# A change to a kernel

A Trainium2 kernel in raw Bass. Each change is traced through the code before it is run; then its result is given, and at the end why.

## The inputs

The reference program's inputs, by name, type and shape:

~~~text
L0_attn_a_x: float32 [4, 512, 128]
L0_attn_a_W: float32 [400, 128]
L0_attn_b_Wi: float32 [128, 128]
L0_attn_b_Wf: float32 [128, 128]
L0_attn_b_Wg: float32 [128, 128]
L0_attn_b_conv_i: float32 [128, 4]
L0_attn_b_conv_f: float32 [128, 4]
L0_attn_b_g_norm_weight: float32 [128]
L0_attn_b_Wo: float32 [128, 128]
L0_ffn_gate_w: float32 [8, 128]
L0_ffn_expert_bias: float32 [8]
L0_ffn_w1: float32 [8, 128, 352]
L0_ffn_w2: float32 [8, 352, 128]
L0_ffn_w3: float32 [8, 128, 352]
~~~

## The kernel

This version passes the check below. Parts that the changes do not touch are left out, as marked.

~~~python
from contextlib import ExitStack
import concourse.bass as bass
from concourse import mybir
F32 = mybir.dt.float32
BF16 = mybir.dt.bfloat16
I32 = mybir.dt.int32
U32 = mybir.dt.uint32
ALU = mybir.AluOpType
ACT = mybir.ActivationFunctionType
AX = mybir.AxisListType
ADD, SUB, MUL = ALU.add, ALU.subtract, ALU.mult
P = 128
B, T, C = 4, 512, 128
NT = B * T // P
TB = T // P
H, HS = 16, 8
VW = HS + 1
GH = 4
NG = H // GH
GROUPS = B * NG
NE, HID = 8, 352
# ... lines 22 to 27 left out
ROWS, OUTS = 12, 8
LN_EPS = 1e-5
LOG_EPS = 1e-7
# ... lines 31 to 50 left out
def build(nc, x, W, Wi, Wf, Wg, conv_i, conv_f, gnw, Wo, gate_w, ebias, w1, w2, w3, out):
# ... lines 52 to 54 left out
    parts_d = nc.dram_tensor("parts", [2, 2, H, 5, HS, T], BF16, kind="Internal").ap()
    gates_d = nc.dram_tensor("gates", [B, 2, 3, H, T], BF16, kind="Internal").ap()
    yr_d = [nc.dram_tensor(f"token_out{m}", [(HT * TOPK + JOBS) * P, C], F32, kind="Internal").ap() for m in range(4)]
    with ExitStack() as ctx:
        def sb(name, shape, dt=F32):
            return ctx.enter_context(nc.sbuf_tensor(name, shape, dt))
        def sem(name):
            return ctx.enter_context(nc.semaphore(name))
        ps = ctx.enter_context(nc.psum_tensor("ps", [P, 8, 512], F32))
        ident = sb("ident", [P, P])
        identb = sb("identb", [P, P], BF16)
        tri = sb("tri", [P, P])
        ones = sb("ones", [P, P])
# ... lines 68 to 81 left out
        WT = sb("WT", [P, 3 * C + H])
# ... lines 83 to 93 left out
        s_const = sem("s_const")
        s_x = [sem(f"s_x{b}") for b in range(B)]
# ... lines 96 to 100 left out
        s_var = sem("s_var")
        s_std = sem("s_std")
# ... lines 103 to 108 left out
        own = {"dve": (nc.vector, s_dve), "act": (nc.scalar, s_act), "pool": (nc.gpsimd, s_pool)}
        def link(ins, who="dve"):
            count[who] += 1
            engine, done = own[who]
            ins.then_inc(done, 1)
            engine.wait_ge(done, count[who])
# ... lines 115 to 117 left out
        def norm_number(n, b):
            return b if n == 0 else B + NORMS.index((n, b))
# ... lines 120 to 141 left out
        def norm_moments(n, b):
# ... lines 143 to 146 left out
            if by_scalar(n, b):
                link(v.tensor_scalar(mneg[:, batch(b)], mv[:, batch(b), 0], -1.0, None, MUL))
            v.tensor_scalar(lnv[:, batch(b)], mv[:, batch(b), 1], LN_EPS, None, ADD).then_inc(s_var, 1)
        def norm_root(n, b):
# ... lines 151 to 153 left out
            if by_scalar(n, b):
                link(ins, who="pool")
                ins = g.tensor_tensor(shift[:, batch(b)], mneg[:, batch(b)], lnr[:, batch(b)], MUL)
            ins.then_inc(s_std, 1)
        def norm_apply(n, b):
# ... lines 159 to 161 left out
            v.wait_ge(s_std, norm_turn(n, b))
            for i in range(TB * b, TB * b + TB):
                v.tensor_scalar(xh[:, i, :], xt[:, i, :], mv[:, i, 0:1], lnr[:, i:i + 1], SUB, MUL).then_inc(s_norm, 1)
        def norm_scalar(b, k):
            a = nc.scalar
            a.wait_ge(s_xTp, norm_number(0, b) + 1)
            a.wait_ge(s_std, norm_turn(1, b))
            for i in range(TB * b + 2 * k, TB * b + 2 * k + 2):
                a.activation(xh[:, i, :], xt[:, i, :], ACT.Identity, bias=shift[:, i:i + 1], scale=lnr[:, i:i + 1]).then_inc(s_nact, 1)
        def turn_tensor(n, b, bank):
# ... lines 172 to 176 left out
            for k in range(TB):
                ins = pe.transpose(ps[:, bank, P * k:P * k + P], xh[:, TB * b + k, :], ident[:, :])
# ... lines 179 to 201 left out
        first = sb("first", [P, NE])
# ... lines 203 to 219 left out
        room = sb("room", [P, (2 * B + B) * T])
        qk = room[:, 0:2 * B * T].rearrange("p (n b t) -> p n b t", n=2, b=B)
        gk = room[0:3 * H, 2 * B * T:3 * B * T].bitcast(BF16).rearrange("r (b n t) -> r b n t", b=B, n=2)
        w13 = room[:, 0:NE * 2 * HID].rearrange("p (e m h) -> p e m h", e=NE, m=2)
        room2 = sb("room2", [P, 2 * 3 * T])
        part = room2[:, :].bitcast(BF16).rearrange("p (a n k t) -> p a n k t", a=2, n=2, k=3)
        rest = sb("rest", [P, 2, T])
        inlane = rest[:, :, :].rearrange("p n t -> p (n t)").bitcast(BF16).rearrange("p (r l) -> p r l", r=TOPK * HT)
        tiled = sb("tiled", [P, ROWS * C])
        rows = tiled[:, :].rearrange("p (n c) -> p n c", n=ROWS)
        def gate_keys(G, r):
            own, n = slice(96, 102), T // 2
            if G % 2 == 0:
                return tiled[own, 4 * C + n * r:4 * C + n * r + n].bitcast(BF16)
            free = xh[own, 3 * TB:4 * TB, :].rearrange("p i c -> p (i c)")
            return (free[:, 0:n], free[:, n:2 * n], WT[own, 0:n], keys[own, :])[r].bitcast(BF16)
# ... lines 236 to 244 stand in the diff
            g.memset(keys[96:99, :].bitcast(BF16), 1.0).then_inc(s_ones, 1)
            g.wait_ge(s_ones, 2)
        w2s = room2[:, 0:NE * len(HC) * C].rearrange("p (e k c) -> p e k c", e=NE, k=len(HC))
        att = ctx.enter_context(ExitStack())
        def asb(name, shape, dt=F32):
            return att.enter_context(nc.sbuf_tensor(name, shape, dt))
        keys = asb("keys", [P, T // 2])
        QS = asb("QS", [102, 2, 8, T], BF16)
        KS = asb("KS", [102, 2, 8, T], BF16)
# ... lines 254 to 259 stand in the diff
        z = asb("z", [P, NT, H])
        az = asb("az", [P, NT, H])
        lg = asb("lg", [P, NT, H])
        Gt = asb("Gt", [P, B, TB, H])
        Ct = asb("Ct", [P, B, TB, H])
        dec = asb("dec", [P, B, NOFF, H])
        rowf = asb("rowf", [P, B, TB, H])
        vp = asb("vp", [P, 2, NOFF, H, VW])
        A = asb("A", [P, 3, 1024])
        Wrows = A[:, 0, 0:3 * C].rearrange("p (n c) -> p n c", n=3)
# ... lines 270 to 277 stand in the diff
        s_wT = sem("s_wT")
        s_wTc = sem("s_wTc")
        s_qkp = sem("s_qkp")
# ... lines 281 to 287 left out
        s_dif = sem("s_dif")
        s_exp = sem("s_exp")
        s_gTp = sem("s_gTp")
# ... lines 291 to 296 stand in the diff
        s_gpart = sem("s_gpart")
        s_vp = sem("s_vp")
        s_store = sem("s_store")
        s_gstore = sem("s_gstore")
        s_early = sem("s_early")
        s_ones = sem("s_ones")
# ... lines 303 to 306 left out
        s_zb = sem("s_zb")
# ... lines 308 to 315 left out
        s_Od = sem("s_Od")
        s_OT = sem("s_OT")
        s_Y = sem("s_Y")
# ... lines 319 to 324 stand in the diff
            return slice(TB * GATE_UNITS[u][0], TB * (GATE_UNITS[u][-1] + 1))
        def unit_of(b):
            return 0 if b == 0 else 1
        NCONST = 17
        PARTS = 9
        STORES = 16 * 8
        def proj_sync():
            sp = nc.sync
            for b in range(B):
                sp.dma_start(xt[:, TB * b:TB * b + TB, :], x_rows[:, TB * b:TB * b + TB, :]).then_inc(s_x[b], 16)
                if b == 0:
                    sp.dma_start(Wrows[:, :, :], W[0:3 * C, :].rearrange("(n p) c -> p n c", p=P)).then_inc(s_w, 16)
                    sp.dma_start(Wgr[:, :], W[3 * C:3 * C + H, :]).then_inc(s_w, 16)
                    sp.dma_start(gwr[:, :], gate_w).then_inc(s_w, 16)
            sp.dma_start(ebt[:, :], ebias.partition_broadcast(P)).then_inc(s_eb, 16)
        def fill_sync():
            sp = nc.sync
            sp.wait_ge(s_const, 4)
# ... lines 343 to 349 left out
        def keys_sync(G):
            sp, b = nc.sync, G // NG
# ... lines 352 to 355 left out
            for r in range(GH):
                sp.dma_start(gate_keys(G, r)[3:6], gates_d[b, 1, :, GH * (G % NG) + r, :]).then_inc(s_keys[G % 2], 16)
# ... lines 358 to 362 left out
        def store_sync(b, which):
            for k in range((3, 5)[which]):
                nc.sync.dma_start(parts_d[b % 2, which, :, k, :, :], part[:, b % 2, which, k % 3, :]).then_inc(s_store, 16)
        def rows_of_sync(b, slot, which, first, n, done):
            sp = nc.sync
            src = parts_d[b % 2, which, first:first + n]
            at = first % 8
            for k in range(3):
                to = (QS, KS)[which][24 * k:24 * k + 24, slot, at:at + n, :]
                pieces = src[:, 0:3] if which == 0 else src[:, k:k + 3]
                sp.dma_start(to, pieces.rearrange("h k d t -> (k d) h t")).then_inc(done, 16)
        def first_stack_sync():
            sp = nc.sync
            sp.wait_ge(s_part, 4)
# ... lines 377 to 379 left out
            sp.wait_ge(s_part, PARTS)
# ... lines 381 to 389 left out
        def stack_sync(n):
            sp, b, half, slot = nc.sync, n // 2, n % 2, n % 2
            if half == 0:
                sp.wait_ge(s_part, PARTS * (b + 1))
# ... lines 394 to 412 left out
        def const_pool():
# ... lines 414 to 416 left out
            def triangle(t, op, fill, base, pattern, cm):
                g.affine_select(out=t[:], in_=t[:], compare_op=op, fill=fill, base=base,
                                pattern=pattern, channel_multiplier=cm).then_inc(s_const, 1)
            part1(ident, 0.0)
            triangle(ident, ALU.not_equal, 1.0, 0, [[-1, P]], 1)
            part1(tri, 1.0)
            triangle(tri, ALU.is_ge, 0.0, 0, [[1, P]], -1)
            g.memset(zeros[:, :], 0.0).then_inc(s_const, 1)
            g.memset(onesb[:, :], 1.0).then_inc(s_const, 1)
            g.memset(ones[:, :], 1.0).then_inc(s_const, 1)
            g.memset(va[:, :, :, HS:VW], 1.0).then_inc(s_const, 1)
            link(g.memset(mhalf[:, :], -0.5), who="pool")
            norm_root(0, 0)
            part1(identb, 0.0)
            triangle(identb, ALU.not_equal, 1.0, 0, [[-1, P]], 1)
            part1(negmask, 0.0)
# ... lines 433 to 439 stand in the diff
            g.iota(iom8[:, :], [[1, NE]], base=-8, channel_multiplier=0, allow_small_or_imprecise_dtypes=True).then_inc(s_const, 1)
            g.iota(iojob[:, :], [[1, JOBS]], base=0, channel_multiplier=0, allow_small_or_imprecise_dtypes=True).then_inc(s_const, 1)
            g.iota(io128[:, :], [[P, HT]], base=0, channel_multiplier=0, allow_small_or_imprecise_dtypes=True).then_inc(s_const, 1)
            g.iota(iolane[:, :], [[1, P]], base=0, channel_multiplier=0, allow_small_or_imprecise_dtypes=True).then_inc(s_const, 1)
            g.iota(idhi[:, :], [[1, 1]], base=HT * TOPK, channel_multiplier=HT * TOPK, allow_small_or_imprecise_dtypes=True).then_inc(s_const, 1)
            g.iota(idpad[:, :], [[P, JOBS]], base=HT * TOPK * (P + 1), channel_multiplier=1, allow_small_or_imprecise_dtypes=True).then_inc(s_const, 1)
# ... lines 446 to 460 stand in the diff
            pe.wait_ge(s_w, 48)
            for n in range(3):
                pe.transpose(ps[:, 7, P * n:P * n + P], Wrows[:, n, :], ident[:, :])
            pe.transpose(ps[:, 7, 3 * P:3 * P + H], Wgr[:, :], ident[0:H, 0:H])
            pe.transpose(ps[:, 7, 3 * P + H:3 * P + H + NE], gwr[:, :], ident[0:NE, 0:NE]).then_inc(s_wT, 1)
        def turn_first_tensor(b):
            if b >= 2:
                nc.tensor.wait_ge(s_xT, b - 1)
            turn_tensor(0, b, b % 2)
        def proj_tensor(b):
            pe = nc.tensor
            pe.wait_ge(s_xT, b + 1)
            if b == 0:
                pe.wait_ge(s_wTc, 2)
            for at, n in enumerate((1, 0)):
                if b:
                    pe.wait_ge(s_qk, 2 * b - 1 + at)
                pe.matmul(ps[:, 2 + n, :], WT[:, C * n:C * n + C], xT[:, T * b:T * b + T],
                          start=True, stop=True).then_inc(s_qkp, 1)
            if b:
                pe.wait_ge(s_vz, b)
            for t in range(TB):
                i = TB * b + t
                ins = pe.matmul(ps[:, 4 + t // 2, 256 * (t % 2):256 * (t % 2) + C + H], xT[:, P * i:P * i + P],
                                WT[:, 2 * C:3 * C + H], start=True, stop=True)
            ins.then_inc(s_vzp, 1)
        def gate_sums_tensor(u):
            pe = nc.tensor
            pe.wait_ge(s_lg, u + 1)
            pe.wait_ge(s_const, 5)
            if u:
                pe.wait_ge(s_gt, 1)
            t, n = unit_tiles(u), TB * H * len(GATE_UNITS[u])
# ... lines 494 to 512 stand in the diff
                a.wait_ge(s_wT, 1)
                a.activation(WT[:, :], ps[:, 7, 0:3 * C + H], ACT.Copy).then_inc(s_wTc, 1)
                a.activation(gwT[:, :], ps[:, 7, 3 * C + H:3 * C + H + NE], ACT.Copy).then_inc(s_wTc, 1)
            turn_scalar(0, b, b % 2)
            for at, n in enumerate((1, 0)):
                a.wait_ge(s_qkp, 2 * b + at + 1)
                a.activation(qk[:, n, b, :], ps[:, 2 + n, :], ACT.Copy).then_inc(s_qk, 1)
            a.wait_ge(s_vzp, b + 1)
            src = ps[:, 4:6, :].rearrange("p k (n c) -> p (k n) c", n=2)
            a.activation(z[:, batch(b), :], src[:, :, C:C + H], ACT.Copy).then_inc(s_z, 1)
        def values_scalar(b):
            a = nc.scalar
            a.wait_ge(s_const, 6)
            for k in range(2):
                i = TB * b + 2 * k
                src = ps[:, 4 + k, :].rearrange("p (n c) -> p n c", n=2)[:, :, 0:C]
                ins = a.activation(va[:, i:i + 2, :, 0:HS], src.rearrange("p n (h d) -> p n h d", h=H), ACT.Copy)
            ins.then_inc(s_vz, 1)
        def gates_scalar(u):
            a = nc.scalar
            t = unit_tiles(u)
            a.wait_ge(s_z, GATE_UNITS[u][-1] + 1)
            link(a.activation(az[:, t], z[:, t], ACT.Abs), who="act")
            link(a.activation(az[:, t], az[:, t], ACT.Exp, scale=-1.0), who="act")
            a.activation(az[:, t], az[:, t], ACT.Ln, bias=1.0).then_inc(s_l, 1)
        def decays_scalar(u):
            a = nc.scalar
            bs = unit_batches(u)
# ... lines 541 to 552 stand in the diff
            link(v.tensor_copy(Ct[:, bs, 1, :], whole[:, :, 0]))
            for i in range(2, TB):
# ... lines 555 to 560 stand in the diff
            parts = G3[:, 0:nb]
            link(v.tensor_copy(parts[:, :, :, 0, :], Gt[:, bs]))
            link(v.tensor_tensor(left, Gt[:, bs], parts[:, :, :, 0, :], SUB))
            link(v.tensor_copy(parts[:, :, :, 1, :], left))
            v.tensor_tensor(parts[:, :, :, 2, :], left, parts[:, :, :, 1, :], SUB).then_inc(s_g3, 1)
        def gate_differences_vector(u):
            v = nc.vector
            bs, nb = unit_batches(u), len(GATE_UNITS[u])
            n = 0
            for i in range(1, TB):
                v.tensor_tensor(dec[:, bs, n:n + i, :], bc(Ct[:, bs, i:i + 1, :], [P, nb, i, H]), Gt[:, bs, 0:i, :], SUB)
                n += i
            v.tensor_tensor(rowf[:, bs, 1:TB, :], Gt[:, bs, 1:TB, :], Ct[:, bs, 1:TB, :], SUB).then_inc(s_dif, 1)
        def gate_rows_vector(b):
            v = nc.vector
            v.wait_ge(s_gTp, b + 1)
            v.tensor_copy(gk[:, b, 0, :], ps[0:3 * H, 7, :]).then_inc(s_gT, 1)
            v.wait_ge(s_gT, b + 1)
            v.tensor_scalar(gk[:, b, 1, :], gk[:, b, 0, :], -1.0, None, MUL).then_inc(s_gpart, 1)
        def bound_vector(b, at):
            v = nc.vector
# ... lines 582 to 608 stand in the diff
            v.tensor_tensor(pt[:, n, 2, :], rest[:, n, :], pt[:, n, 1, :], SUB).then_inc(s_part, 1)
        def parts_vector(b, step):
            v = nc.vector
            pt = part[:, b % 2]
            done = PARTS * b
            n = (step - 1) % 2
            if step == 0:
                if b >= 2:
                    v.wait_ge(s_store, STORES * (b - 1))
                v.tensor_scalar(qk[:, 0, b, :], qk[:, 0, b, :], fs[:, b:b + 1], None, MUL).then_inc(s_part, 1)
            elif step <= 2:
                v.wait_ge(s_part, done + 1)
                v.tensor_copy(pt[:, n, 0, :], qk[:, n, b, :]).then_inc(s_part, 1)
            elif step <= 4:
                v.wait_ge(s_part, done + 3)
                v.tensor_tensor(rest[:, n, :], qk[:, n, b, :], pt[:, n, 0, :], SUB).then_inc(s_part, 1)
            elif step <= 6:
                v.wait_ge(s_part, done + 5)
                v.tensor_copy(pt[:, n, 1, :], rest[:, n, :]).then_inc(s_part, 1)
            else:
                v.wait_ge(s_part, done + 7)
                v.tensor_tensor(pt[:, n, 2, :], rest[:, n, :], pt[:, n, 1, :], SUB).then_inc(s_part, 1)
        def parts_scalar(b, step):
            a = nc.scalar
            n, k = (step - 1) % 2, step // 5
            a.wait_ge(s_part, PARTS * b + (5 if k else 1))
            a.activation(part[:, b % 2, n, k, :], rest[:, n, :] if k else qk[:, n, b, :], ACT.Copy).then_inc(s_part, 1)
        def decayed_pool(b, n):
            g = nc.gpsimd
            if n == 0:
                g.wait_ge(s_exp, 2 * unit_of(b) + 2)
                g.wait_ge(s_vz, b + 1)
                if b >= 2:
                    g.wait_ge(s_pv, 2 * NG * (b - 1))
            j = OFF[n][1]
            g.tensor_tensor(vp[:, b % 2, n, :, :], va[:, TB * b + j, :, :],
                            bc(dec[:, b, n, :].unsqueeze(2), [P, H, VW]), MUL).then_inc(s_vp, 1)
        AT_OFF, AT_DIA = PAIRS + 3, PAIRS + 4
        AT_TAKE_OFF, AT_TAKE_DIA = PAIRS + 2, PAIRS + 3
# ... lines 648 to 656 stand in the diff
                stage(G)
        def heads_of(p):
            return [PLAN[u][1] for u in (2 * p, 2 * p + 1) if PLAN[u][0] == "diag"]
        X_TAKEN, X_ENDS = range(35, 40), 55
# ... lines 661 to 667 stand in the diff
        def diff_before(hh):
            return max((h for h in range(hh) if diff_banks[h] == diff_banks[hh]), default=-1)
        def scores_tensor(G, p):
            pe = nc.tensor
            b, g = divmod(G, NG)
# ... lines 673 to 699 left out
                    block(0, 256, r, 1, 2 * P)
                    ins = block(256, 256, r + 1, 1, 2 * P)
            ins.then_inc(s_S, 1)
# ... lines 703 to 709 stand in the diff
                    pe.wait_ge(s_xT, norm_number(1, 0) + 1)
                h = 4 * half + r
                dst = ps[:, diff_banks[hh], :]
# ... lines 713 to 715 left out
                pe.matmul(dst, identb[:, :], negmask[:, :, :].rearrange("p j t -> p (j t)"), start=False, stop=True,
                          skip_group_check=True).then_inc(s_D, 1)
        def off_sums_tensor(G):
            pe = nc.tensor
            b, g = divmod(G, NG)
            if G == 0:
                pe.wait_ge(s_zb, 2)
# ... lines 723 to 726 left out
            for n, (i, j) in enumerate(OFF):
                for r in range(GH):
                    u, col = block_at(r, i, j)
                    ins = pe.matmul(ps[32 * r:32 * r + VW, BK_OFF, P * i:P * i + P], vp[:, b % 2, n, GH * g + r, :],
                                    PP[:, G % 2, u, col:col + P], start=(n == 0), stop=False, skip_group_check=True)
            ins.then_inc(s_pv, 1)
        def diagonal_sums_tensor(G):
            pe = nc.tensor
            b, g = divmod(G, NG)
# ... lines 736 to 738 left out
            for j in range(TB):
                for r in range(GH):
                    u, col = block_at(r, j, j)
                    ins = pe.matmul(ps[32 * r:32 * r + VW, BK_DIA, P * j:P * j + P], va[:, TB * b + j, GH * g + r, :],
                                    PP[:, G % 2, u, col:col + P], start=(j == 0), stop=False, skip_group_check=True)
            ins.then_inc(s_pv, 1)
        def turn_sums_tensor(G, part2):
            pe = nc.tensor
            pe.wait_ge(s_Od if part2 else s_Oo, G + 1)
            bank = BK_DIA if part2 else BK_OFF
            for k in range(4) if part2 else range(3):
                ins = pe.transpose(ps[:, bank, P * k:P * k + P], OT[:, (3 if part2 else 0) + k, :], ident[:, :])
            ins.then_inc(s_OT, 1)
        def heads_tensor():
            pe = nc.tensor
            pe.wait_ge(s_vz, B)
            pe.wait_ge(s_fill, 64)
            pe.wait_ge(s_const, 8)
            for U in range(LAST):
                if U < PAIRS * GROUPS:
                    scores_tensor(*divmod(U, PAIRS))
                at(U, AT_OFF, off_sums_tensor)
# ... lines 761 to 766 stand in the diff
        def heads_vector():
            v = nc.vector
            for U in range(LAST):
# ... lines 770 to 773 left out
                    bank = BK_S + 2 * (U % 2)
                    v.tensor_scalar(A[:, U % 3, :].bitcast(I32), ps[:, bank:bank + 2, :].rearrange("p k t -> p (k t)").bitcast(I32),
                                    0x7fffffff, None, ALU.bitwise_and).then_inc(s_A, 1)
# ... lines 777 to 791 stand in the diff
                prepare_heads_vector(U)
                if U in TAIL:
                    job_vector(TAIL.index(U))
        def combine_vector(G, part2):
            v = nc.vector
            b, g = divmod(G, NG)
            v.wait_ge(s_OT, 2 * G + 1 + part2)
            turned = ps[:, BK_DIA if part2 else BK_OFF, :].rearrange("p (k r c) -> p k r c", r=GH, c=32)[:, :, :, 0:VW]
            hs = slice(GH * g, GH * g + GH)
            if not part2:
                v.tensor_tensor(tmp[:], turned[:, 0:3], bc(rowf[:, b, 1:TB, hs].unsqueeze(3), [P, 3, GH, VW]), MUL).then_inc(s_Y, 1)
# ... lines 803 to 807 left out
            if g == NG - 1 and b == B - 1:
                for n in range(3):
                    normal_vector(b, n)
        def normal_vector(b, n):
# ... lines 812 to 814 left out
            if n == 1:
                link(v.tensor_tensor(YS[:, :, :, 0:HS], YS[:, :, :, 0:HS], bc(rn[:, :, :].unsqueeze(3), [P, TB, H, HS]), MUL))
            if n == 2:
                xb = xt[:, TB * b:TB * b + TB, :].rearrange("p t (h d) -> p t h d", h=H)
                v.tensor_tensor(xb, xb, YS[:, :, :, 0:HS], ADD).then_inc(s_xa, 1)
                v.wait_ge(s_xa, b + 1)
        def square_scalar(G, p):
            a = nc.scalar
# ... lines 823 to 829 stand in the diff
                         bias=feps[:, G // NG:G // NG + 1]).then_inc(s_Q, 1)
        def gate_scalar(G, r):
            a = nc.scalar
            hh = GH * G + r
            a.wait_ge(s_D, hh + 1)
            if hh >= 4:
                a.wait_ge(s_PD, hh - 3)
            a.activation(E[:, hh % 4, :], ps[:, diff_banks[hh], :], ACT.Exp).then_inc(s_E, 1)
        def take_sums_scalar(G, diagonal):
# ... lines 839 to 842 left out
            if diagonal:
                a.activation(OT[:, 3:7, :].rearrange("p k t -> p (k t)"), ps[:, BK_DIA, :], ACT.Copy).then_inc(s_Od, 1)
            else:
                a.activation(OT[:, 0:3, :].rearrange("p k t -> p (k t)"), ps[:, BK_OFF, P:512], ACT.Copy).then_inc(s_Oo, 1)
        def heads_scalar():
            a = nc.scalar
            for U in range(LAST):
                prepare_heads_scalar(U, True)
                if U < PAIRS * GROUPS:
                    G, p = divmod(U, PAIRS)
                    for r in heads_of(p):
# ... lines 854 to 860 stand in the diff
                prepare_heads_scalar(U, False)
                if U in TAIL:
                    job_scalar(TAIL.index(U))
        def heads_pool():
            g = nc.gpsimd
            for G in range(GROUPS):
                for r in range(GH):
                    u = PLAN.index(("diag", r))
                    hh = GH * G + r
                    g.wait_ge(s_E, hh + 1)
                    g.wait_ge(s_Q, PAIRS * G + u // 2 + 1)
# ... lines 872 to 879 stand in the diff
        att.close()
        turned = sb("turned", [P, 2, 4, P])
        silu = sb("silu", [P, 2, HID])
# ... lines 883 to 898 left out
        msq = sb("msq", [P, B, TB])
        rms = sb("rms", [P, B, TB])
# ... lines 901 to 945 left out
        BK_A, BK_B, BK_R, BK_Y, BK_F, BK_I, BK_X = 0, 1, 3, 4, 5, 6, 7
        TAIL = [81, 83, 85, 87]
        IN_HEADS = {'sums0': 31, 'moments0': 32, 'apply0': (34, 35), 'turn0': 37, 'sums1': 51, 'moments1': 52, 'apply1': (54, 55),
                    'turn1': 57, 'logits': 58,
                    'softmax': 59, 'exp': 60, 'top': 61, 'first': 62, 'second': 63, 'ranks': 64, 'weigh': 64, 'scale0': 65,
# ... lines 951 to 954 left out
        IN_FIRST = {'stats': 4, 'apply': 5, 'turn': 6, 'logits': 7, 'softmax': 8, 'exp': 8, 'top': 9, 'first': 10, 'second': 11,
                    'ranks': 12, 'weigh': 12, 'scale': (12, 13), 'slots': 13, 'spread': 14, 'lanes': (15, 16), 'number': 17,
                    'ids': 17, 'experts': 18, 'taps': 19}
        def later(first, scale):
            at = {'add x': (0, 1), 'stats x': (1, 2), 'apply x': (2, 3), 'turn x': (3, 4), 'project': (4, 6), 'taps': (4, 6),
# ... lines 960 to 962 left out
                  'logits': 15, 'softmax': 15, 'exp': 15, 'top': 16, 'first': 16, 'second': 17, 'ranks': 18, 'weigh': 17,
                  'scale': scale, 'slots': 18, 'spread': 19, 'lanes': (19, 20), 'number': 20, 'ids': 20, 'experts': 20,
                  'root x': (-2, -1), 'rms': (6, 8), 'root y': (8, 10)}
            return {k: tuple(n + first for n in slots) if type(slots) is tuple else slots + first for k, slots in at.items()}
# ... lines 967 to 993 left out
        def weights_sync():
            sp = nc.sync
            sp.wait_ge(s_part, PARTS * B)
            sp.wait_ge(s_store, STORES * B)
            sp.dma_start(w13[:, :, 0, 0:HID], w1.rearrange("e c h -> c e h")).then_inc(s_ww, 16)
            sp.dma_start(w13[:, :, 1, 0:HID], w3.rearrange("e c h -> c e h")).then_inc(s_ww, 16)
            for k, (h0, hw) in enumerate(HC):
# ... lines 1001 to 1026 left out
        def prepare_scalar(m, stage):
# ... lines 1028 to 1031 left out
            if stage == "high":
                a.wait_ge(s_eq, m + 1)
                a.activation(injobid[:, :, 0, :], injob[:], ACT.Copy, scale=idhi[:, 0:1]).then_inc(s_in, 1)
        def scale_scalar(m, part2):
# ... lines 1036 to 1038 left out
            for i in range(TB * part2, TB * part2 + TB):
                for k in range(TOPK):
                    ins = a.activation(xs[:, i, k, :], xh[:, HT * hf + i, :], ACT.Copy, scale=wts[:, k, i:i + 1])
            ins.then_inc(s_scaled, 1)
        def prepare_vector(m, stage):
# ... lines 1044 to 1047 left out
            def both(ap):
# ... lines 1049 to 1051 left out
            if stage == "softmax":
                v.wait_ge(s_lgp, m + 1)
                if m == 0:
                    v.wait_ge(s_eb, 16)
                    v.wait_ge(s_const, NCONST)
                lgt = ps[:, BK_X, 0:64].rearrange("p (t e) -> p t e", e=NE)
                link(v.tensor_reduce(m1[:, :], lgt, AX.X, ALU.max))
                v.tensor_tensor(L8[:], lgt, e8(m1[:, :]), SUB).then_inc(s_rd, 1)
            if stage == "top":
                v.wait_ge(s_re, m + 1)
                link(v.tensor_reduce(m1[:, :], L8[:], AX.X, ADD))
                link(v.reciprocal(m1[:, :], m1[:, :]))
                link(v.tensor_tensor(L8[:], L8[:], e8(m1[:, :]), MUL))
                link(v.tensor_tensor(V8[:], L8[:], bc(ebt[:, :].unsqueeze(1), [P, HT, NE]), ADD))
            for k in range(TOPK):
                if stage != ("first", "second")[k]:
                    continue
                link(v.tensor_reduce(m1[:, :], V8[:], AX.X, ALU.max))
                link(v.tensor_tensor(Q8[:], V8[:], e8(m1[:, :]), ALU.is_equal))
                link(v.tensor_tensor(Q8[:], Q8[:], iom(), MUL))
                link(v.tensor_reduce(m2[:, :], Q8[:], AX.X, ALU.min))
                link(v.tensor_tensor(oh[:, k], iom(), e8(m2[:, :]), ALU.is_equal))
                if k == 0:
                    link(v.scalar_tensor_tensor(V8[:], oh[:, 0], NEG, V8[:], MUL, ADD))
                else:
                    v.tensor_tensor(chosen[:], oh[:, 0], oh[:, 1], ADD).then_inc(s_M, 1)
            if stage == "weigh":
                link(v.tensor_tensor(Q16[:], oh[:], both(L8[:]), MUL))
                v.tensor_reduce(wts[:], Q16[:], AX.X, ADD).then_inc(s_wts, 1)
# ... lines 1081 to 1103 left out
            if stage == "spread2":
# ... lines 1105 to 1108 left out
                v.tensor_tensor(injobid[:, :, 1, :], injob[:], bc(idlo[:].rearrange("p k t -> p (k t)").unsqueeze(2), wide), MUL).then_inc(s_in, 1)
# ... lines 1110 to 1170 left out
        def gather_pool(J):
# ... lines 1172 to 1176 left out
            if J == 0:
                g.wait_ge(s_store, STORES * B)
            if J >= ROWS:
                g.wait_ge(s_tp, turns(J - ROWS))
            g.indirect_dma_start(rows[:, J % ROWS, :], None, xs_d[m],
                                 bass.IndirectOffsetOnAxis(ap=id_in[:, m % 2, s:s + 1], axis=0)).then_inc(s_row[J % ROWS], 16)
# ... lines 1183 to 1238 left out
        def up_tensor(J):
# ... lines 1240 to 1248 left out
            pe.matmul(ps[:, BK_A, 0:HID], turned[:, n % 2, 3, :], w13[:, bass.ds(e, 1), 0, :].squeeze(1), start=True, stop=True).then_inc(s_AB, 1)
            if J >= 2:
                pe.wait_ge(s_hid, J - 1)
            pe.matmul(ps[:, BK_B + J % 2, 0:HID], turned[:, n % 2, 3, :], w13[:, bass.ds(e, 1), 1, :].squeeze(1), start=True, stop=True).then_inc(s_AB, 1)
# ... lines 1253 to 1374 left out
        def mix_vector(J):
# ... lines 1376 to 1381 left out
            v.tensor_tensor(hid[:, J % 2, 0:HID], silu[:, J % 2, :], ps[:, BK_B + J % 2, 0:HID], MUL).then_inc(s_hid, 1)
# ... lines 1383 to 1441 left out
        def rec_sync():
# ... lines 1443 to 1445 left out
            for k, w in enumerate((Wf, Wi, Wg)):
                sp.dma_start(win[:, k, :], w).then_inc(s_wh, 16)
            sp.dma_start(wout[:, :], Wo).then_inc(s_wh, 16)
            for k, w in enumerate((conv_f, conv_i)):
                sp.dma_start(cw[:, k, :], w).then_inc(s_wh, 16)
            sp.dma_start(gn[:, :], gnw.rearrange("(d a) -> d a", a=1)).then_inc(s_wh, 16)
        def norm_weight_vector():
            v = nc.vector
            v.wait_ge(s_wh, 16 * 7)
            v.tensor_scalar(gnh[:, :], gn[:, :], -0.5, None, MUL).then_inc(s_gnh, 1)
        def project_tensor(b):
# ... lines 1457 to 1460 left out
            for k, bank in enumerate((BK_F, BK_I)):
# ... lines 1462 to 1468 left out
        def taps_scalar(b):
# ... lines 1470 to 1475 left out
            for k, (bank, to) in enumerate(((BK_F, fg), (BK_I, ui))):
                a.wait_ge(s_raw, 3 * b + k + 1)
                a.activation(to[:, b % 2, :], ps[:, bank, :], ACT.Copy, scale=cw[:, k, CONV_K - 1:CONV_K]).then_inc(s_tap, 1)
            a.wait_ge(s_raw, 3 * b + 3)
            a.activation(sg[:, b % 2, :], ps[:, BK_X, :], ACT.Silu).then_inc(s_sg, 1)
        def conv_vector(b, k):
            v = nc.vector
            bank, to, done = ((BK_F, fg, s_cf), (BK_I, ui, s_ci))[k]
            v.wait_ge(s_tap, 2 * b + k + 1)
            for d in range(1, CONV_K):
                tap = cw[:, k, CONV_K - 1 - d:CONV_K - d]
                ins = v.scalar_tensor_tensor(to[:, b % 2, d:T], ps[:, bank, 0:T - d], tap, to[:, b % 2, d:T], MUL, ADD)
                if d < CONV_K - 1:
                    link(ins)
            ins.then_inc(done, 1)
        def tanh_scalar(b):
            a = nc.scalar
            a.wait_ge(s_cf, b + 1)
            a.activation(th[:, b % 2, :], fg[:, b % 2, :], ACT.Tanh, scale=0.5).then_inc(s_th, 1)
# ... lines 1495 to 1498 left out
        def gate_vector(b):
            v = nc.vector
            v.wait_ge(s_th, b + 1)
            v.tensor_scalar(fg[:, b % 2, :], th[:, b % 2, :], 0.5, 0.5, MUL, ADD).then_inc(s_fg, 1)
        def recur_vector(b):
# ... lines 1504 to 1506 left out
            v.scalar_tensor_tensor(ui[:, b % 2, :], th[:, b % 2, :], 1.0, si[:, b % 2, :], SUB, MUL).then_inc(s_u, 1)
# ... lines 1508 to 1510 left out
            v.tensor_tensor_scan(rec[:, b % 2, :], fg[:, b % 2, :], ui[:, b % 2, :], 0.0, MUL, ADD).then_inc(s_rec, 1)
# ... lines 1512 to 1517 left out
            v.scalar_tensor_tensor(og[:, b % 2, :], rec[:, b % 2, :], gnh[:, 0:1], sg[:, b % 2, :], MUL, MUL).then_inc(s_og, 1)
        def squares_scalar(b):
# ... lines 1520 to 1523 left out
            a.activation(osq[:, b % 2, :], rec[:, b % 2, :], ACT.Square, scale=0.5).then_inc(s_sq, 1)
        def out_bank(b):
            return BK_I if b % 2 else BK_F
        def finish_tensor(b):
# ... lines 1528 to 1535 left out
            for t in range(TB):
                ins = pe.matmul(ps[:, BK_X, t:t + 1], osq[:, b % 2, P * t:P * t + P], ones[:, 0:1], start=True, stop=True)
            ins.then_inc(s_ho, 1)
        def means_vector(b):
            v = nc.vector
            v.wait_ge(s_ho, b + 1)
            v.tensor_scalar(msq[:, b, :], ps[:, BK_X, 0:TB], 1.0 / C, LN_EPS, MUL, ADD).then_inc(s_ms, 1)
# ... lines 1543 to 1546 left out
        def output_vector(b):
            v = nc.vector
            v.wait_ge(s_rt, b + 1)
            for t in range(TB):
                i = TB * b + t
                v.scalar_tensor_tensor(xt[:, i, :], ps[:, out_bank(b), P * t:P * t + P], rms[:, b, t:t + 1], xt[:, i, :], MUL, ADD).then_inc(s_xr, 1)
# ... lines 1553 to 1582 left out
        def _(sp):
# ... lines 1584 to 1587 left out
            for n in range(1, 2 * B):
                if n == 2 * B - 1:
# ... lines 1590 to 1600 left out
            for b in range(B):
                back_sync(1, b)
                if b % 2:
                    for b2 in (b - 1, b):
                        sp.wait_ge(s_xm, B + b2 + 1)
                        sp.dma_start(out_rows[:, batch(b2), :], xt[:, batch(b2), :]).then_inc(s_out, 16)
            sp.wait_ge(s_out, 16 * B)
# ... lines 1608 to 1615 left out
        def _(a):
            proj_scalar(0)
            gates_scalar(0)
            values_scalar(0)
            for b in range(1, B):
                proj_scalar(b)
# ... lines 1622 to 1645 stand in the diff
        @block.vector
        def _(v):
            norm_stats(0, 0)
            norm_stats(0, 1)
            norm_apply(0, 0)
            norm_stats(0, 2)
            norm_apply(0, 1)
# ... lines 1653 to 1673 stand in the diff
            add_vector(1, 2)
            add_vector(1, 3)
_INS = ['L0_attn_a_x', 'L0_attn_a_W', 'L0_attn_b_Wi', 'L0_attn_b_Wf', 'L0_attn_b_Wg', 'L0_attn_b_conv_i',
        'L0_attn_b_conv_f', 'L0_attn_b_g_norm_weight', 'L0_attn_b_Wo', 'L0_ffn_gate_w', 'L0_ffn_expert_bias',
        'L0_ffn_w1', 'L0_ffn_w2', 'L0_ffn_w3']
def kernel(**inputs):
# ... lines 1680 to 1689 left out
    args.append(nc.dram_tensor("out_0_dram", (B, T, C), F32, kind="ExternalOutput").ap())
# ... lines 1691 to 1693 left out
~~~

## The check

Each version is built for the chip and then run in the instruction-level simulator with its race detector on. The run must end, and the outputs must be finite and agree with the reference within bounds. A version can fail by a data race, a semaphore race, a deadlock, NaN or inf, wrong values, a read of memory that it has not written, or a refusal by the build. The simulator fills memory that was never written with NaN and refuses most reads of bytes that still belong to an earlier tile.

## Change 1, to the kernel above

~~~diff
--- before.py
+++ after.py
@@ -236,9 +236,11 @@
         def key_ones_pool(odd):
             g = nc.gpsimd
             if not odd:
+                g.wait_ge(s_std, B)
                 g.memset(tiled[96:99, 4 * C:12 * C].bitcast(BF16), 1.0).then_inc(s_ones, 1)
                 g.wait_ge(s_ones, 1)
                 return
+            g.wait_ge(s_const, NCONST)
             g.wait_ge(s_vzp, B)
             link(g.memset(xh[96:99, 3 * TB:4 * TB, :].rearrange("p i c -> p (i c)").bitcast(BF16), 1.0), who="pool")
             link(g.memset(WT[96:99, 0:T // 2].bitcast(BF16), 1.0), who="pool")
@@ -254,6 +256,8 @@
         PP = asb("PP", [P, 2, UNITS, 512])
         mx = asb("mx", [P, B, 2])
         mxa = asb("mxa", [P, B, 2])
+        most = asb("most", [4, 3])
+        mostd = asb("mostd", [4, 3, 4])
         fs = asb("fs", [P, B])
         feps = asb("feps", [P, B])
         va = asb("va", [P, NT, H, VW])
@@ -270,8 +274,9 @@
         Wgr = A[0:H, 0, 3 * C:4 * C]
         gwr = A[0:NE, 0, 4 * C:5 * C]
         E = asb("E", [P, 4, 512])
-        G3 = E[:, 0, 0:9 * TB * H // 2].bitcast(BF16).rearrange("p (b i k h) -> p b i k h", b=3, i=TB, k=3)
         OT = asb("OT", [P, 7, P])
+        turned3 = OT[:, 0:3, :].rearrange("p k t -> p (k t)")
+        G3 = turned3[:, 0:9 * TB * H // 2].bitcast(BF16).rearrange("p (b i k h) -> p b i k h", b=3, i=TB, k=3)
         tmp = asb("tmp", [P, 3, GH, VW])
         YS = asb("YS", [P, TB, H, VW])
         rn = asb("rn", [P, TB, H])
@@ -291,6 +296,8 @@
         s_gT = sem("s_gT")
         s_g3 = sem("s_g3")
         s_mx = sem("s_mx")
+        s_mxt = sem("s_mxt")
+        s_most = sem("s_most")
         s_mxa = sem("s_mxa")
         s_fs = sem("s_fs")
         s_part = sem("s_part")
@@ -319,6 +326,10 @@
         s_xa = sem("s_xa")
         BK_S, BK_D, BK_OFF, BK_DIA, BK_T = 0, 4, 5, 6, 7
         GATE_UNITS = ((0,), (1, 2, 3))
+        BOUND_UNITS = ((0,), (1,), (2, 3))
+        BK_M = 7
+        def bound_unit(b):
+            return min(b, 2)
         def unit_batches(u):
             return slice(GATE_UNITS[u][0], GATE_UNITS[u][-1] + 1)
         def unit_tiles(u):
@@ -433,7 +444,6 @@
             triangle(negmask, ALU.is_ge, NEG, 0, [[0, TB], [1, P]], -1)
             for b in range(1, B):
                 norm_root(0, b)
-            bound_pool(0)
             key_ones_pool(False)
             part1(trib, 1.0)
             triangle(trib, ALU.is_ge, 0.0, -1, [[1, P]], -1)
@@ -446,15 +456,22 @@
             g.iota(idlo[:, :, :], [[1, TOPK], [TOPK, HT]], base=0, channel_multiplier=0, allow_small_or_imprecise_dtypes=True).then_inc(s_const, 1)
             part1(carry1, 1.0)
             g.memset(carry1[:, :, 0:1], 0.0).then_inc(s_const, 1)
-            bound_pool(1)
             key_ones_pool(True)
             for n in range(NOFF):
                 decayed_pool(0, n)
-        def bound_pool(b):
-            g = nc.gpsimd
-            g.wait_ge(s_mx, 2 * (b + 1))
-            g.partition_all_reduce(mxa[:, b, :], mx[:, b, :], P, bass.bass_isa.ReduceOp.max).then_inc(s_mxa, 1)
-            g.wait_ge(s_mxa, b + 1)
+        def bound_turn_tensor(u):
+            pe = nc.tensor
+            bs = BOUND_UNITS[u]
+            n = 2 * len(bs)
+            pe.wait_ge(s_mx, 2 * (bs[-1] + 1))
+            if u == 0:
+                pe.wait_ge(s_wTc, 2)
+            pe.transpose(ps[0:n, BK_M, 0:P], mx[:, bs[0]:bs[-1] + 1, :].rearrange("p b n -> p (b n)"), ident[:, :]).then_inc(s_mxt, 1)
+        def bound_spread_tensor(u):
+            pe = nc.tensor
+            n = 2 * len(BOUND_UNITS[u])
+            pe.wait_ge(s_most, u + 1)
+            pe.matmul(ps[:, BK_M, P:P + n], ones[0:n, :], mostd[0:n, u, 0:n], start=True, stop=True).then_inc(s_mxa, 1)
         def weights_tensor():
             pe = nc.tensor
             pe.wait_ge(s_const, 1)
@@ -494,19 +511,22 @@
             for o, m in ((0, tri), (n, ones)):
                 ins = pe.matmul(ps[:, 6, o:o + n], m[:, :], lg[:, t, :].rearrange("p t h -> p (t h)"), start=True, stop=True)
             ins.then_inc(s_gp, 1)
-        def gate_turn_tensor(u):
-            pe = nc.tensor
+        def gate_turn_tensor(b):
+            pe = nc.tensor
+            u = unit_of(b)
             pe.wait_ge(s_g3, u + 1)
             pe.wait_ge(s_const, 8)
-            for k, b in enumerate(GATE_UNITS[u]):
-                if b == 0:
-                    pe.wait_ge(s_wTc, 2)
-                else:
-                    pe.wait_ge(s_gT, b)
-                for i in range(TB):
-                    ins = pe.matmul(ps[0:3 * H, 7, P * i:P * i + P], G3[:, k, i, :, :].rearrange("p k h -> p (k h)"), identb[:, :],
-                                    start=True, stop=True)
-                ins.then_inc(s_gTp, 1)
+            if b == 0:
+                pe.wait_ge(s_wTc, 2)
+                pe.wait_ge(s_fs, 1)
+            else:
+                pe.wait_ge(s_gT, b)
+                pe.wait_ge(s_fs, 2)
+            k = b - GATE_UNITS[u][0]
+            for i in range(TB):
+                ins = pe.matmul(ps[0:3 * H, 7, P * i:P * i + P], G3[:, k, i, :, :].rearrange("p k h -> p (k h)"), identb[:, :],
+                                start=True, stop=True)
+            ins.then_inc(s_gTp, 1)
         def proj_scalar(b):
             a = nc.scalar
             if b == 0:
@@ -541,12 +561,15 @@
             a.wait_ge(s_dif, u + 1)
             a.activation(dec[:, bs], dec[:, bs], ACT.Exp).then_inc(s_exp, 1)
             a.activation(rowf[:, bs, 1:TB, :], rowf[:, bs, 1:TB, :], ACT.Exp).then_inc(s_exp, 1)
-        def gates_vector(u):
-            v = nc.vector
-            t, bs, nb = unit_tiles(u), unit_batches(u), len(GATE_UNITS[u])
-            n = TB * H * nb
+        def gate_logs_vector(u):
+            v = nc.vector
+            t = unit_tiles(u)
             v.wait_ge(s_l, u + 1)
             v.scalar_tensor_tensor(lg[:, t], z[:, t], 0.0, az[:, t], ALU.min, SUB).then_inc(s_lg, 1)
+        def gate_totals_vector(u):
+            v = nc.vector
+            bs, nb = unit_batches(u), len(GATE_UNITS[u])
+            n = TB * H * nb
             v.wait_ge(s_gp, u + 1)
             own, whole = (ps[:, 6, o:o + n].rearrange("p (b t h) -> p b t h", b=nb, t=TB) for o in (0, n))
             v.tensor_copy(Gt[:, bs, 0, :], own[:, :, 0])
@@ -555,6 +578,9 @@
                 link(v.tensor_tensor(Ct[:, bs, i, :], Ct[:, bs, i - 1, :], whole[:, :, i - 1], ADD))
             v.tensor_tensor(Gt[:, bs, 1:TB, :], Ct[:, bs, 1:TB, :], own[:, :, 1:TB], ADD).then_inc(s_gt, 1)
             v.wait_ge(s_gt, u + 1)
+        def gate_parts_vector(u):
+            v = nc.vector
+            t, bs, nb = unit_tiles(u), unit_batches(u), len(GATE_UNITS[u])
             if u:
                 v.wait_ge(s_gTp, 1)
             left = az[:, t].rearrange("p (b i) h -> p b i h", b=nb)
@@ -582,27 +608,35 @@
             n = (1, 0)[at]
             v.wait_ge(s_qk, 2 * b + at + 1)
             v.tensor_reduce(mx[:, b, n:n + 1], qk[:, n, b, :], AX.X, ALU.max, apply_absolute_value=True).then_inc(s_mx, 1)
-        def bound_scale_vector(b):
-            v = nc.vector
-            v.wait_ge(s_mxa, b + 1)
-            own = fs[:, b:b + 1]
-            link(v.tensor_scalar(mxa[:, b, :], mxa[:, b, :], 1e-8, None, MUL))
-            link(v.tensor_tensor(own, mxa[:, b, 0:1], mxa[:, b, 1:2], MUL))
+        def bound_most_vector(u):
+            v = nc.vector
+            n = 2 * len(BOUND_UNITS[u])
+            v.wait_ge(s_mxt, u + 1)
+            link(v.tensor_reduce(most[0:n, u:u + 1], ps[0:n, BK_M, 0:P], AX.X, ALU.max))
+            v.tensor_scalar(mostd[0:n, u, 0:n], ident[0:n, 0:n], most[0:n, u:u + 1], None, MUL).then_inc(s_most, 1)
+        def bound_scale_vector(u):
+            v = nc.vector
+            first, last = BOUND_UNITS[u][0], BOUND_UNITS[u][-1] + 1
+            n = 2 * (last - first)
+            v.wait_ge(s_mxa, u + 1)
+            own, both = fs[:, first:last], mxa[:, first:last, :]
+            link(v.tensor_scalar(both.rearrange("p b n -> p (b n)"), ps[:, BK_M, P:P + n], 1e-8, None, MUL))
+            link(v.tensor_tensor(own, both[:, :, 0], both[:, :, 1], MUL))
             link(v.tensor_scalar(own, own, 1e-20, 1e30, ALU.max, ALU.min))
             link(v.reciprocal(own, own))
             link(v.tensor_scalar(own, own, 1.25, 1.0, MUL, ALU.min))
-            v.tensor_scalar(feps[:, b:b + 1], own, LOG_EPS, None, MUL).then_inc(s_fs, 1)
-        def first_parts_vector(n):
-            v = nc.vector
-            pt = part[:, 0]
-            done = 0 if n else 4
+            v.tensor_scalar(feps[:, first:last], own, LOG_EPS, None, MUL).then_inc(s_fs, 1)
+        def first_parts_vector(b, n):
+            v = nc.vector
+            pt = part[:, b]
+            done = PARTS * b + (0 if n else 4)
             if n == 0:
-                v.tensor_scalar(qk[:, 0, 0, :], qk[:, 0, 0, :], fs[:, 0:1], None, MUL).then_inc(s_part, 1)
+                v.tensor_scalar(qk[:, 0, b, :], qk[:, 0, b, :], fs[:, b:b + 1], None, MUL).then_inc(s_part, 1)
                 done += 1
                 v.wait_ge(s_part, done)
-            v.tensor_copy(pt[:, n, 0, :], qk[:, n, 0, :]).then_inc(s_part, 1)
+            v.tensor_copy(pt[:, n, 0, :], qk[:, n, b, :]).then_inc(s_part, 1)
             v.wait_ge(s_part, done + 1)
-            v.tensor_tensor(rest[:, n, :], qk[:, n, 0, :], pt[:, n, 0, :], SUB).then_inc(s_part, 1)
+            v.tensor_tensor(rest[:, n, :], qk[:, n, b, :], pt[:, n, 0, :], SUB).then_inc(s_part, 1)
             v.wait_ge(s_part, done + 2)
             v.tensor_copy(pt[:, n, 1, :], rest[:, n, :]).then_inc(s_part, 1)
             v.wait_ge(s_part, done + 3)
@@ -648,9 +682,9 @@
         AT_TURN_OFF, AT_TURN_DIA = 2 * PAIRS + 1, 2 * PAIRS + 2
         LAST = PAIRS * (GROUPS + 1) + 4
         AT_NORMAL = (8, 9, 10)
-        LATE_BOUNDS = {9: (2, 0), 10: (2, 1), 11: (3, 0), 12: (3, 1)}
-        LATE_SCALES = {17: 2, 18: 3}
-        LATE_BOUNDS_POOL = {11: 2, 12: 3}
+        FRONT = {'totals': 0, 'parts': 1, 'rows': {2: 1, 3: 2, 4: 3}, 'differences': 5, 'clear': {1: 5, 3: 6},
+                 'bounds': {5: 2, 6: 3}, 'most': 7, 'scale': 8}
+        T_STARTS = 10
         def at(U, offset, stage):
             G, n = divmod(U - offset, PAIRS)
             if 0 <= G < GROUPS and n == 0:
@@ -661,7 +695,7 @@
         diff_banks = []
         for U in range(PAIRS * GROUPS):
             for r in heads_of(U % PAIRS):
-                other = len(diff_banks) % 2 and U not in X_TAKEN and U < X_ENDS
+                other = len(diff_banks) % 2 and U not in X_TAKEN and T_STARTS <= U < X_ENDS
                 diff_banks.append(BK_T if other else BK_D)
         x_first = max(hh for hh in range(GROUPS * GH) if diff_banks[hh] == BK_T and hh < GH * (X_TAKEN[0] // PAIRS))
         x_last = max(hh for hh in range(GROUPS * GH) if diff_banks[hh] == BK_T)
@@ -703,7 +737,7 @@
             for r in heads_of(p):
                 hh = GH * G + r
                 if diff_banks[hh] == BK_T and diff_before(hh) < 0:
-                    pe.wait_ge(s_gT, B)
+                    pe.wait_ge(s_fs, len(BOUND_UNITS))
                 if diff_before(hh) >= 0:
                     pe.wait_ge(s_E, diff_before(hh) + 1)
                 if diff_banks[hh] == BK_T and U >= X_TAKEN[-1]:
@@ -761,6 +795,14 @@
                 at(U, AT_DIA, diagonal_sums_tensor)
                 at(U, AT_TURN_OFF, lambda G: turn_sums_tensor(G, False))
                 at(U, AT_TURN_DIA, lambda G: turn_sums_tensor(G, True))
+                if U == FRONT['totals']:
+                    gate_sums_tensor(1)
+                if U in FRONT['rows']:
+                    gate_turn_tensor(FRONT['rows'][U])
+                if U == FRONT['most']:
+                    bound_turn_tensor(2)
+                if U == FRONT['scale']:
+                    bound_spread_tensor(2)
                 prepare_heads_tensor(U)
                 if U in TAIL:
                     job_tensor(TAIL.index(U))
@@ -777,15 +819,26 @@
                 at(U, AT_TURN_OFF, lambda G: combine_vector(G, False))
                 at(U, AT_TURN_DIA, lambda G: combine_vector(G, True))
                 b, k = divmod(U, PAIRS * NG)
-                if U in (1, 2):
+                if U == FRONT['totals']:
+                    gate_totals_vector(1)
+                if U == FRONT['parts']:
+                    gate_parts_vector(1)
+                if U in FRONT['rows']:
+                    gate_rows_vector(FRONT['rows'][U])
+                if U == FRONT['differences']:
+                    gate_differences_vector(1)
+                if U in FRONT['bounds']:
+                    for n in range(2):
+                        bound_vector(FRONT['bounds'][U], n)
+                if U == FRONT['most']:
+                    bound_most_vector(2)
+                if U == FRONT['scale']:
+                    bound_scale_vector(2)
+                if U in FRONT['clear']:
                     if U == 1:
                         v.wait_ge(s_vz, B)
-                    v.memset(ps[:, (BK_OFF, BK_DIA)[U - 1], :], 0.0).then_inc(s_zb, 1)
-                if U in LATE_BOUNDS:
-                    bound_vector(*LATE_BOUNDS[U])
-                if U in LATE_SCALES:
-                    bound_scale_vector(LATE_SCALES[U])
-                if b + 1 < B and k in (0, 3, 4, 7, 8):
+                    v.memset(ps[:, FRONT['clear'][U], :], 0.0).then_inc(s_zb, 1)
+                if 0 < b < B - 1 and k in (0, 3, 4, 7, 8):
                     parts_vector(b + 1, k)
                 if b and k in AT_NORMAL:
                     normal_vector(b - 1, AT_NORMAL.index(k))
@@ -823,7 +876,7 @@
             U = PAIRS * G + p
             a.wait_ge(s_A, U + 1)
             if p == 0 and G % NG == 0:
-                a.wait_ge(s_fs, G // NG + 1)
+                a.wait_ge(s_fs, bound_unit(G // NG) + 1)
             if G >= 2 and p == 0:
                 a.wait_ge(s_pv, 2 * (G - 1))
             a.activation(PP[:, G % 2, 2 * p:2 * p + 2, :].rearrange("p k t -> p (k t)"), A[:, U % 3, :], ACT.Square,
@@ -854,7 +907,9 @@
                         gate_scalar(G, r)
                     square_scalar(G, p)
                 b, k = divmod(U, PAIRS * NG)
-                if b + 1 < B and k in (1, 2, 5, 6):
+                if U == FRONT['differences'] + 1:
+                    decays_scalar(1)
+                if 0 < b < B - 1 and k in (1, 2, 5, 6):
                     parts_scalar(b + 1, k)
                 at(U, AT_TAKE_OFF, lambda G: take_sums_scalar(G, False))
                 at(U, AT_TAKE_DIA, lambda G: take_sums_scalar(G, True))
@@ -872,8 +927,6 @@
                     w = PP[:, G % 2, u, :]
                     g.tensor_tensor(w, w, E[:, hh % 4, :], MUL).then_inc(s_PD, 1)
                     prepare_heads_pool(hh)
-                    if hh in LATE_BOUNDS_POOL:
-                        bound_pool(LATE_BOUNDS_POOL[hh])
                     n = GH * (G % NG) + r - GH - 2
                     if 0 <= n < NOFF and G // NG + 1 < B:
                         decayed_pool(G // NG + 1, n)
@@ -1622,24 +1675,26 @@
                 values_scalar(b)
             gates_scalar(1)
             decays_scalar(0)
-            decays_scalar(1)
             heads_scalar()
             for J in range(len(TAIL), ALL):
                 job_scalar(J)
         @block.tensor
         def _(pe):
             weights_tensor()
-            for b in range(2):
-                turn_first_tensor(b)
-                proj_tensor(b)
+            turn_first_tensor(0)
+            proj_tensor(0)
+            turn_first_tensor(1)
+            bound_turn_tensor(0)
+            bound_spread_tensor(0)
             gate_sums_tensor(0)
+            proj_tensor(1)
             turn_first_tensor(2)
             gate_turn_tensor(0)
             proj_tensor(2)
             turn_first_tensor(3)
             proj_tensor(3)
-            gate_sums_tensor(1)
-            gate_turn_tensor(1)
+            bound_turn_tensor(1)
+            bound_spread_tensor(1)
             heads_tensor()
             for J in range(len(TAIL), ALL):
                 job_tensor(J)
@@ -1653,21 +1708,24 @@
             norm_stats(0, 3)
             bound_vector(0, 0)
             bound_vector(0, 1)
-            first_parts_vector(1)
+            bound_most_vector(0)
+            first_parts_vector(0, 1)
+            bound_scale_vector(0)
+            first_parts_vector(0, 0)
             norm_apply(0, 2)
-            bound_scale_vector(0)
-            first_parts_vector(0)
-            gates_vector(0)
+            gate_logs_vector(0)
+            gate_totals_vector(0)
+            gate_parts_vector(0)
             gate_rows_vector(0)
             norm_apply(0, 3)
             gate_differences_vector(0)
             bound_vector(1, 0)
             bound_vector(1, 1)
-            gates_vector(1)
-            for b in range(1, B):
-                gate_rows_vector(b)
-            gate_differences_vector(1)
+            first_parts_vector(1, 1)
+            bound_most_vector(1)
             bound_scale_vector(1)
+            first_parts_vector(1, 0)
+            gate_logs_vector(1)
             heads_vector()
             for J in range(len(TAIL), ALL):
                 job_vector(J)
~~~

### Trace

1. Hunks in order.
- `key_ones_pool`: adds waits `s_std >= B` (even) and `s_const >= NCONST` (odd).
- New tiles `most` [4,3], `mostd` [4,3,4]; `G3` moves from `E` to `OT[:, 0:3]`; new semaphores `s_mxt`, `s_most`; `BOUND_UNITS`, `BK_M = 7`.
- `bound_pool` goes; `bound_turn_tensor` and `bound_spread_tensor` write bank 7.
- `gate_turn_tensor` works per batch and waits on `s_fs`.
- `gates_vector` splits into logs, totals, parts; `bound_most_vector` is new; `bound_scale_vector` reads bank 7; `first_parts_vector` takes `b`.
- `FRONT`, `T_STARTS = 10`; the first `BK_T` user waits `s_fs >= 3` instead of `s_gT >= B`.
- Heads loops: unit 1 gate work and unit 2 bounds (banks 6, 7) at U = 0..8, bank 6 clear at U = 3, parts only for `0 < b < B - 1`.
- `square_scalar` waits `bound_unit`; `decays_scalar(1)` moves to U = 6; prologue orders change.

2. Pool waits. `s_std >= 4` follows `norm_root(0, 0..3)` on the same queue. For `NCONST = 17`: four from `ident` and `tri`, four memsets, then `identb`, and so on. `part1` is left out, so the count cannot be formed. All visible `s_const` increments precede `key_ones_pool(True)` on Pool, and the passing DVE wait `s_const >= NCONST` shows the value is reached. The removed `g.wait_ge(s_mxa, ...)` waits also held Pool back behind K and Q of batch 1. `key_ones_pool(True)` keeps `s_vzp >= B` for `xh` and `WT`.

3. Operands. The transpose output `ps[0:n, 7, 0:128]` is fp32 with n = 2, 2, 4, from `mx` [128, n] against the full `ident`. The matmul `ones[0:n, :]` by `mostd[0:n, u, 0:n]` gives [128, n], column c being the maximum c. `mostd` is written just before `s_most`. DVE takes one PSUM input each time, all starting at partition 0. `G3` needs 9·4·16/2 = 288 floats of the 384 in `turned3`. PE's read of `ones` follows Pool's `norm_root(0, 0)`, through `s_std` and the norm chain; the exact link lies partly in left-out lines.

4. Prologue deadlock? PE `bound_turn_tensor(0)` needs `s_mx >= 2`. DVE `bound_vector(0, ·)` needs `s_qk` 1, 2 from `proj_scalar(0)`, which needs nothing from PE later than `proj_tensor(0)`. `bound_most_vector(0)` feeds `bound_spread_tensor(0)`, then `bound_scale_vector(0)`. PE `gate_sums_tensor(0)` needs `s_lg >= 1`, which DVE gives after `norm_apply(0, 2)`; that needs Pool's `s_std` only. `gate_turn_tensor(0)` precedes `proj_tensor(2)` and needs `s_g3 >= 1`, reachable. `bound_turn_tensor(1)` needs `s_mx >= 4`, given after `norm_apply(0, 3)`. `first_parts_vector(1, 1)` waits `s_part` 10..12 on its own increments; `(1, 0)` starts at `done` 13, then 14..17, ending at 18 = `PARTS * 2`. No cycle.

5. Bank 7 in the prologue. Turn(0) waits `s_wTc >= 2`. Spread(u) waits `s_most`, after DVE's reduce. `gate_turn_tensor(0)` waits `s_fs >= 1`. Does `bound_turn_tensor(1)` overwrite bank 7 before `gate_rows_vector(0)` copies it? It waits `s_mx >= 4`; those reduces follow `v.wait_ge(s_gT, 1)` on DVE. Closed.

6. Bank 7 in heads. `gate_turn_tensor(1)` at U = 2 waits `s_gT >= 1`, `s_fs >= 2`; U = 3, 4 wait `s_gT >= 2, 3`. `bound_turn_tensor(2)` at U = 7 waits `s_mx >= 8`, issued at U = 6 after `v.wait_ge(s_gT, 4)` at U = 4. The first `BK_T` difference (U >= 10) waits `s_fs >= 3`. `s_fs` ends at 3, and `bound_unit(3) + 1 = 3`. Ordered throughout.

7. Bank 6. `gate_sums_tensor(1)` at U = 0 waits `s_lg >= 2` and `s_gt >= 1`. The clear at U = 3 follows `v.wait_ge(s_gt, 2)`. `off_sums_tensor(0)` waits `s_zb >= 2` at `AT_OFF = PAIRS + 3`. With `PP` of UNITS slots and ten parts-free steps per batch (`k` up to 10, `x_first`, LAST near 88), PAIRS is 5 by `TAIL`: 5·17 + 4 = 89. So `AT_OFF = 8`, later than U = 3.

8. `G3` in `OT`. DVE writes it at U = 1 after `s_gTp >= 1`; PE reads it at U = 2..4. ACT first writes `OT[:, 0:3]` at `AT_TAKE_OFF`; by its source it follows `off_sums_tensor(0)`, later on PE than the last `gate_turn_tensor`. The Trainium skill, "TensorE: Matmul & The Clock Gate", states matmuls complete in program order. The wait lines of `take_sums_scalar` are left out.

9. Decays. `decays_scalar(1)` at U = 6 waits `s_dif >= 2` from DVE U = 5. `decayed_pool(1, 0)` at hh = 6 waits `s_exp >= 4`; ACT at U = 6 has issued heads only up to about hh = 5..7 with `s_PD >= hh - 3`, met before hh = 6. `rowf` batch 1 is read at U near 31, after later ACT work.

10. `gate_differences_vector(1)` at U = 5 reads `Gt`, `Ct`, guarded by `v.wait_ge(s_gt, 2)`. `gate_parts_vector(1)` overwrites `az`, which `gate_logs_vector(1)` read; `s_gp` follows `s_lg`. Closed.

11. `rest` and `part`. `first_parts_vector(1, 1)` writes `rest[:, 1]`; its last batch 0 reader incremented `s_part` 4, covered by later waits. `parts_vector(2, 0)` at U = 20 waits `s_store >= STORES`, reads `fs[:, 2]` written at U = 8 with a `link` after it. `s_part` increments for batch 1 now all come from DVE.

12. SP order. `stack_sync(2)` can pass `s_part >= 18` much earlier than before, while the gate rows of batch 1 now arrive only at U = 2. The store of `gk` to `gates_d` and the slot waits lie in left-out lines 352–412. If SP blocked on `s_gpart` for batches 1..3 before loading what PE needs at U = 0..4, PE would stall. PE at those U needs stack 0 and keys of G = 0 only, which depend on batch 0; the SP order is not printed.

13. `s_part` waits in `first_stack_sync`: `>= 4` and `>= 9`. The increments are chained by DVE's own waits up to 9, but the tenth, from `first_parts_vector(1, 1)`, follows with no wait on 9 directly. `v.wait_ge(s_gp, 1)` and links on `s_dve` lie between. The Trainium skill, "PSUM — Partial Sum Buffer", calls the VectorE queue strict FIFO, and all increments for batches 0 and 1 come from that one engine. Likewise `s_part` 4 to 5 and 13 to 14. No second incrementer for batches 0 and 1.

14. `feps` is read by ACT after `s_fs`. The in-place scale of `qk[:, 0, 1]` follows the reduce of it, known done through `s_mx`, `s_mxt` and `s_mxa`.

15. Weighing. No printed line gives a certain fault. The riskiest new access is bank 7, shared by four users, closed by `pe.wait_ge(s_fs, 2)`, `s_mx >= 8` after `s_gT >= 4`, and `s_fs >= 3`. The remaining risk is a race or stall in the unprinted SP code, and the dropped Pool waits. The forecast is a pass.

Verdict before the run: it passes the check (chance of passing: 62 in 100).

### Result

The version passed the check. It also gave the right result on a Trainium2 chip.

## Why change 1 passed

A near version failed with a data race:

~~~text
RaceCondition: Serialization hazard (Pool instruction with Q7 core 6 writing SBUF partitions 96-111 then Pool instruction with Q7 core 0 writing SBUF partitions 96-111): the earlier instruction is Pool instruction #22 and engine Pool is only synchronized with Pool instructions through #20 when the current instruction issues; two Q7 cores both reading, or both writing, the same 16 SBUF partitions at the same time can corrupt data and hang the Pool engine (seen on trn2 hardware). Make the Pool engine wait for the earlier instruction's completion before it issues the current one.
Earlier instruction:
[cut]
~~~

From that version to this one:

~~~diff
--- before.py
+++ after.py
@@ -237,7 +237,9 @@
             g = nc.gpsimd
             if not odd:
+                g.wait_ge(s_std, B)
                 g.memset(tiled[96:99, 4 * C:12 * C].bitcast(BF16), 1.0).then_inc(s_ones, 1)
                 g.wait_ge(s_ones, 1)
                 return
+            g.wait_ge(s_const, NCONST)
             g.wait_ge(s_vzp, B)
             link(g.memset(xh[96:99, 3 * TB:4 * TB, :].rearrange("p i c -> p (i c)").bitcast(BF16), 1.0), who="pool")
~~~

The weakest place was the Pool queue. `key_ones_pool` memsets operands that start at partition 96 (`tiled[96:99, ...]`, `xh[96:99, ...]`). Q7 cores count from the operand's start partition, so core 0 writes partitions 96-111, which core 6 writes in a preceding 128-partition instruction. The rule comes from the message: two cores writing the same 16 partitions must be ordered by a completion wait. The Trainium skill, "GPSIMD Engine Reference", adds that consecutive Pool instructions are no barrier between cores.

In the passing kernel, `bound_pool` stood before both `key_ones_pool` calls and ended in `g.wait_ge(s_mxa, b + 1)`, a wait on Pool's own last instruction. The change removes it and substitutes two waits. `g.wait_ge(s_std, B)` covers the four `norm_root(0, ·)` increments. `g.wait_ge(s_const, NCONST)` covers the `carry1` memset, the 17th increment: six triangles and memsets through `va`, then `identb`, `negmask`, `trib`, seven iotas, `carry1`.

The near version lacks both waits. Its message shows core 6 then core 0 on partitions 96-111, with #22 as the earlier instruction and Pool synchronized only through #20. The pair is not named; it is likely a `norm_root` write and the `tiled` memset, which comes first. A version with only one of the waits was not run.

The trace in hindsight. Steps 4 to 7 (no cycle, banks 6 and 7 ordered) carried the forecast. The trace missed the Q7 hazard: step 2 checked the two new waits only for reachability and read the removed `s_mxa` waits as data waits, not as Pool's wait on itself.

Step 2 is false twice. "four from `ident` and `tri`": two, one per triangle, since `va` is the sixth increment (`s_const >= 6`). "the count cannot be formed": printed increments total 17.

Step 7 guessed `PAIRS` = 5; steps 9 and 11 used it. Its "ten parts-free steps per batch" is false: with that value a batch has 20 steps and the parts take `k` = 0..8, which leaves eleven. Steps 3, 8 and 12 rested on left-out lines. The pass settles the SP stall doubt of step 12 and the dropped Pool waits of step 15.

To carry over. When a change removes a Pool block, check whether it ended in a wait on Pool's own completion. A following Pool write that starts at another partition, such as 96, so that another Q7 core writes the same 16 partitions, needs a new wait whose count includes the preceding Pool instruction, or an explicit drain.
